# A change to a kernel

A Trainium2 kernel in raw Bass. Each change is traced through the code before it is run; then its result is given, and at the end why.

## The kernel

This version passes the check below. Parts that the changes do not touch are left out, as marked.

~~~python
from contextlib import ExitStack
import concourse.bass as bass
from concourse import mybir
ALU = mybir.AluOpType
ACT = mybir.ActivationFunctionType
AX = mybir.AxisListType.X
F32 = mybir.dt.float32
F32R = mybir.dt.float32r
BF16 = mybir.dt.bfloat16
I32 = mybir.dt.int32
P = 128
B = 8
T = 112
S2 = 375
D = 256
DC = D // P
R = B * T
CR = S2 // 3
EPS = 1e-5
HALF = R // 2
# ... lines 21 to 26 left out
class Memory:
# ... lines 28 to 33 left out
    def sb(self, name, shape, dt=F32):
        size = 1
        for n in shape[1:]:
            size *= n
        words = size if dt != BF16 else size // 2
        view = self.arena[0:shape[0], self.at:self.at + words]
        self.at += words + words % 2
        assert self.at <= self.words, (self.phase, name, self.at)
        if dt != F32:
            view = view.bitcast(dt)
        if len(shape) > 2:
            names = "abcd"[:len(shape) - 1]
            view = view.rearrange(f"p ({' '.join(names)}) -> p {' '.join(names)}",
                                  **dict(zip(names, shape[1:])))
        return view
    def rounded(self, name, shape):
        return self.ctx.enter_context(self.nc.sbuf_tensor(f"{self.phase}_{name}", shape, F32R))
    def ps(self, name, banks=1):
# ... lines 52 to 68 left out
def broadcast_rows(ap, rows):
    return bass.AP(tensor=ap.tensor, offset=ap.offset, ap=[[0, rows], *[list(d) for d in ap.ap]])
# ... lines 71 to 98 left out
class Normalized:
    def __init__(self, m, st, out, banks, twice=False, affine=None, place=None):
# ... lines 101 to 104 left out
        self.xn = place if place is not None else m.sb("n_xn", [T, B, D])
# ... lines 106 to 162 left out
def narrow_attention(nc, st, phase, io, wq, wk, wv, wo, qb, kb, vb, ob, group=None, mask=None, gate=0, next_twice=False, spare=None):
    x, ident, tg, banks = st["x"], st["ident"], st["tanh_g"], st["banks"]
    headmask = st["headmask"]
    H, W, KEYS, PAD, NC = 16, 16, S2, 378, 3
# ... lines 167 to 175 left out
    first = [("K", 0, 0), ("Q", 0, 0), ("K", 1, 0), ("Q", 1, 0), ("V", 0, 0), ("V", 1, 0)]
    first_bank = [7, 6, 5, 4, 7, 6]
    later = {8: ("Q", 0, 1), 16: ("Q", 1, 1)}
    for b in range(B):
        if b + 1 < B:
            for k, kind, arg in ((2, "K", 0), (3, "K", 1), (6, "V", 0), (7, "V", 1)):
# ... lines 182 to 188 left out
    place = {p: j for j, p in enumerate(ordered)}
    LAST = max(later) + 1
    def moved(p):
        return tuple(1 + sum(q[0] in kinds for q in ordered[:place[p]]) for kinds in ("KVO", "I", "Q"))
    with ExitStack() as ctx:
# ... lines 194 to 202 left out
        xs, qm = m.sb("xs", [P, DC, R]), m.sb("qm", [P, DC, 2, R])
# ... lines 204 to 215 left out
        if grouped:
            gp = [m.sb(f"gp{u}", [T, KEYS]) for u in range(2)]
            mk = [m.sb(f"mk{u}", [T, KEYS], I32) for u in range(2)]
# ... lines 219 to 221 left out
        psT, psO, psP = [banks[:, 4 + j, :] for j in range(2)], banks[:, 6, :], banks[:, 7, :]
# ... lines 223 to 280 left out
        def _(pool):
# ... lines 282 to 292 left out
            def expand(gg):
# ... lines 294 to 297 left out
                pool.tensor_copy(invx[gg % 2].rearrange("t (h w) -> t h w", w=W),
                                 inv[:, u, 8 * g:8 * g + 8].unsqueeze(2).to_broadcast([T, 8, W])
# ... lines 300 to 341 left out
        def _(pe):
            def piece(p, bank):
# ... lines 344 to 346 left out
                if kind == "K":
# ... lines 348 to 387 left out
            def scores(n):
                b, i, s = n // STEPS, n // 2 % 4, n % 2
                u, g, e = b % 2, i // 2, i % 2
                if n % STEPS == 0:
                    pe.wait_ge(piece_moved, moved(("K", 1, b))[0])
# ... lines 393 to 402 left out
            def turn(n):
                for s in range(2):
# ... lines 405 to 413 left out
                    for c in range(NC):
                        mm = pe.transpose(psT[s][0:SZ, c * T:(c + 1) * T], prob[n % 4 * 2 + s][:, SZ * c:SZ * c + SZ],
# ... lines 416 to 438 left out
            for j, p in enumerate(first):
                if p == ("K", 0, 0):
# ... lines 441 to 467 left out
        def _(dve):
            def evacuate(p, bank):
# ... lines 470 to 472 left out
                dve.wait_ge(piece_ready, place[p] + 1)
# ... lines 474 to 476 left out
                if kind == "K":
# ... lines 478 to 482 left out
                elif kind == "V":
                    for i, ch in enumerate(((0, 1), (2,))[arg]):
                        flat = v[u][:, ch, :, :].rearrange("k h w -> k (h w)")
                        dims = [list(d) for d in flat.ap]
                        dst = bass.AP(tensor=flat.tensor, offset=flat.offset,
                                      ap=[dims[0], [64, 8], [48, 2], [1, W]])
                        op = dve.tensor_tensor(dst, ps[0:SZ, D * i:D * i + D].rearrange("k (h e w) -> k h e w", e=2, w=W),
                                               vbs[0:SZ, :].rearrange("k (h e w) -> k h e w", e=2, w=W), ALU.add)
# ... lines 491 to 504 left out
            def maximum(n):
# ... lines 506 to 517 left out
                else:
                    dve.tensor_reduce(negmax[:, r, :], banks[0:T, j:j + 2, 0:KEYS], AX, ALU.max,
                                      negate=True).then_inc(max_ready, 2)
            def copy_turned(n):
# ... lines 522 to 524 left out
                dve.tensor_copy(probT[n % 4 * 2 + 1].rearrange("k c t -> k (c t)"), psT[1][0:SZ, 0:NC * T]
# ... lines 526 to 540 left out
            dve.tensor_reduce(qmask, headmask[:].rearrange("p (a e) -> p e a", e=2), AX, ALU.add
# ... lines 542 to 571 left out
        def _(act):
            def high_context(b):
                u = b % 2
                act.wait_ge(raw_loaded[u], 16 * (b // 2) + 16)
                if b > 1:
                    act.wait_ge(piece_ready, place["V", 1, b - 2] + 1)
# ... lines 578 to 593 left out
            def copy_turned(n):
# ... lines 595 to 597 left out
                act.copy(probT[n % 4 * 2].rearrange("k c t -> k (c t)"), psT[0][0:SZ, 0:NC * T]
                         ).then_inc(copied0, 1)
            def odd(p, bank):
                kind, arg, f = p
                act.wait_ge(piece_ready, place[p] + 1)
# ... lines 603 to 611 left out
            def spread(gg):
                act.wait_ge(piece_ready, place["I", gg % 2, gg // 2] + 1)
# ... lines 614 to 619 left out
            for z in (z for slot in kvT for z in slot):
# ... lines 621 to 644 left out
def wide_attention(nc, st, phase, xT, io, wq, wk, wv, wo, latent_gb, ctx_gb, gate=0):
    x, ident, tg, headmask, banks = st["x"], st["ident"], st["tanh_g"], st["headmask"], st["banks"]
    H, KEYS, NC = 16, S2 + T, 4
# ... lines 648 to 654 left out
    first = [("C", 0, 0), ("C", 1, 0), ("K", 0, 0), ("Q", 0, 0), ("K", 1, 0), ("Q", 1, 0), ("K", 2, 0), ("Q", 2, 0),
             ("V", 0, 0), ("V", 1, 0), ("V", 2, 0)]
    steps = []
    for n in range(PAIRS + 4):
        b, k, g = n // STEPS, n % STEPS, n + AHEAD
        keys = [("K", g % STEPS, g // STEPS)] if g < PAIRS else []
# ... lines 661 to 671 left out
    place = {p: j for j, p in enumerate(ordered)}
    with ExitStack() as ctx:
        rounded_words = 6 * DC * INNER + 4 * DC * EVEN + 2 * KR * EVEN + 2 * MC * HALF + 2 * DC * R
# ... lines 675 to 679 left out
        xs = [m.rounded(f"x_{k}", [P, DC, R]) for k in ("high", "low")]
# ... lines 681 to 698 left out
        psT, psO = [banks[:, 2 + s, :] for s in range(2)], [banks[:, 4 + j, :] for j in range(2)]
# ... lines 700 to 718 left out
        def wait_moved(eng, p):
            kinds, sem = ("CV", act_moved) if p[0] in "CV" else ("KQO", dve_moved)
            eng.wait_ge(sem, sum(z[0] in kinds for z in ordered[:place[p] + 1]))
        def wait_piece(eng, p):
            eng.wait_ge(piece_ready, place[p] + 1)
# ... lines 724 to 805 left out
        def _(pe):
            def piece(p):
                kind, arg, b = p
                z, j = kvT[b % 2], place[p]
# ... lines 810 to 817 left out
                elif kind == "K":
# ... lines 819 to 842 left out
            def scores(n):
                b, k = n // STEPS, n % STEPS
                wait_moved(pe, ("K", k, b))
# ... lines 846 to 855 left out
            def turn(n):
                for s in range(2):
# ... lines 858 to 860 left out
                    for c in range(NC):
                        mm = pe.transpose(psT[s][0:SZ, c * T:(c + 1) * T], prob[n % PR][s][:, SZ * c:SZ * c + SZ],
# ... lines 863 to 909 left out
        def _(dve):
            highs = [0]
            def evacuate(p):
                kind, arg, b = p
                ps = banks[:, 6 + place[p] % 2, :]
                wait_piece(dve, p)
                if kind == "K":
# ... lines 917 to 954 left out
            def maximum(n):
                dve.wait_ge(s_ready, n + 1)
                dve.tensor_reduce(negmax[:, n % 4, :], banks[0:T, 0:2, 0:KEYS], AX, ALU.max,
# ... lines 958 to 1011 left out
        def _(act):
            def evacuate(p):
                kind, arg, b = p
                ps = banks[:, 6 + place[p] % 2, :]
# ... lines 1016 to 1038 left out
            def copy_turned(n):
                for s in range(2):
                    act.wait_ge(t_ready, 2 * n + s + 1)
                    act.copy(probT[n % 2][s].rearrange("k c t -> k (c t)"), psT[s][0:SZ, 0:NC * T]
# ... lines 1043 to 1046 left out
            for z in (z for slot in kvT for z in slot):
# ... lines 1048 to 1076 left out
def single_attention(nc, st, phase, io, wq, wk, wv, gate=1):
    x, ident, tg, banks = st["x"], st["ident"], st["tanh_g"], st["banks"]
    NC = 3
    SCALE = 1.0 / 16
    ctxT, ctx_rows = io["ctxT"], io["ctx"]
    with ExitStack() as ctx:
        m = Memory(nc, ctx, st, phase, words=ARENA)
        mix = m.sb("mix", [P, DC, D])
        xs, qs = (m.sb(n, [P, DC, R]) for n in ("xs", "qs"))
# ... lines 1086 to 1092 left out
        psS, psT, psU, psV = ([banks[:, 2 * n + u, :] for u in range(2)] for n in range(4))
# ... lines 1094 to 1125 left out
        def _(pe):
# ... lines 1127 to 1144 left out
            def turn(b):
# ... lines 1146 to 1148 left out
                for c in range(NC):
                    mm = pe.transpose(psT[b % 2][0:CR, c * T:(c + 1) * T], prob[b % 2][:, CR * c:CR * c + CR],
# ... lines 1151 to 1204 left out
        def _(dve):
            def maximum(b):
                dve.wait_ge(s_ready, b + 1)
                dve.tensor_reduce(negmax[:, b:b + 1], psS[b % 2][0:T, 0:S2], AX, ALU.max, negate=True
# ... lines 1209 to 1246 left out
        def _(act):
# ... lines 1248 to 1257 left out
            def move_turned(b):
# ... lines 1259 to 1261 left out
                act.copy(probT[b % 2].rearrange("k c t -> k (c t)"), psT[b % 2][0:CR, 0:NC * T]).then_inc(t_moved, 1)
# ... lines 1263 to 1390 left out
def shift_ffn(nc, st, xT, io, gate=5):
    x, tg = st["x"], st["tanh_g"]
    with ExitStack() as ctx:
# ... lines 1394 to 1397 left out
        mixed = [m.sb(f"mixed{j}", [P, DC, R]) for j in range(2)]
        relu = m.sb("relu", [P, 4, HALF])
        kT = m.sb("kT", [P, DC, R])
# ... lines 1401 to 1486 left out
                act.activation(r[:, b, :], psR[b % 4][0:T, 0:D], ACT.Sigmoid).then_inc(r_done, 1)
CAP = 30.0
class Assignment:
    def __init__(self, m, st, xT, wgT, ps, size, blocks, late, gate=6):
        self.wgT, self.xT, self.st, self.gate = wgT, xT, st, gate
        self.size, self.blocks, self.late = size, blocks, late
        self.spans = (R + size - 1) // size
        self.E = E = wgT.shape[1]
        scratch = xT[:].rearrange("p c r -> p (c r)")
        self.at = 0
        def place(*shape):
            words = 1
            for n in shape:
                words *= n
            view = scratch[0:T, self.at:self.at + words]
            self.at += words
            names = "abcd"[:len(shape)]
            if len(shape) > 1:
                view = view.rearrange(f"t ({' '.join(names)}) -> t {' '.join(names)}", **dict(zip(names, shape)))
            return view
        (self.capped, self.shifted, self.e, self.p, self.eq1, self.w1, self.p2, self.eq2, self.w2,
         self.base) = (place(B, E) for n in range(10))
        self.over, self.before_more, self.picked = place(E, self.spans - 1), place(E, E), place(2, B, E)
        self.reached, self.inside = place(2 * B, blocks + 1), place(2 * B, blocks)
        assert self.at <= scratch.shape[1]
        self.wg = m.sb("r_wg", [P, DC, E])
        self.one = m.sb("r_one", [T, 2, B, E])
        self.rev, self.before = m.sb("r_rev", [T, B, E]), m.sb("r_before", [T, E, E])
        self.row_at, self.starts = m.sb("r_row_at", [T, size]), m.sb("r_starts", [T, blocks + 2])
        self.e_at, self.t_at, self.b_at = m.sb("r_e_at", [T, E]), m.sb("r_t_at", [T, 1]), m.sb("r_b_at", [T, 2 * B])
        self.upper, self.ones = m.sb("r_upper", [T, T], BF16), m.sb("r_ones", [T, T], BF16)
        self.upper_f = m.sb("r_upper_f", [T, T])
        self.sel = m.sb("r_sel", [T, B + 1, E], BF16)
        self.top, self.itop, self.max, self.sum, self.inv = (m.sb(f"r_{n}", [T, B]) for n in (
            "top", "itop", "max", "sum", "inv"))
        self.best, self.first = m.sb("r_best", [T, 2, B]), m.sb("r_first", [T, 2, B])
        self.more, self.start, self.last = (m.sb(f"r_{n}", [T, E]) for n in ("more", "start", "last"))
        self.slot, self.block_of, self.row = (m.sb(f"r_{n}", [T, 2 * B]) for n in ("slot", "block_of", "row"))
        self.row_b = m.sb("r_row_b", [T, size], BF16)
# ... lines 1526 to 1540 stand in the diff
         self.s_token_made, self.s_slot_made, self.s_weighted, self.s_parts_made, self.s_weights_listed,
         self.s_slot_weighted) = (m.sem(f"r_{n}") for n in (
             "loaded", "consts", "l_ready", "capped_done", "shifted_done", "e_done", "step", "sel_made", "counted",
             "expert_made", "hot_made", "listed", "token_made", "slot_made", "weighted", "parts_made", "weights_listed",
             "slot_weighted"))
        self.hot = None
    def sync(self, sp):
        sp.dma_start(self.wg[:], self.wgT.rearrange("(c p) e -> p c e", p=P)).then_inc(self.s_loaded, 16)
    def gpsimd(self, pool):
        E, s = self.E, self.s_consts
        def numbers(out, pattern, base=0, by_partition=0):
            pool.iota(out, pattern, base=base, channel_multiplier=by_partition,
                      allow_small_or_imprecise_dtypes=True).then_inc(s, 1)
        numbers(self.rev, [[0, B], [-1, E]], base=E)
        numbers(self.before, [[1, E], [-1, E]])
        numbers(self.upper_f, [[1, T]], by_partition=-1)
        numbers(self.row_at, [[1, self.size]])
        numbers(self.starts, [[self.size, self.blocks + 2]])
        numbers(self.e_at, [[1, E]])
# ... lines 1560 to 1572 stand in the diff
            for k in range(DC):
                mm = pe.matmul(self.psL[:, b, :], self.xT[:, k, b * T:(b + 1) * T], self.wg[:, k, :],
                               start=(k == 0), stop=(k == DC - 1))
        mm.then_inc(self.s_l_ready, 1)
    def tensor_count(self, pe):
        E = self.E
        pe.wait_ge(self.s_consts, self.CONSTS)
        pe.wait_ge(self.s_sel_made, 1)
        flat = self.sel.rearrange("t b e -> t (b e)")
        pe.matmul(self.psC, self.upper, flat, start=True, stop=False)
        for b in range(B):
            n = B - b
            mm = pe.matmul(self.psC[:, (b + 1) * E:(B + 1) * E].rearrange("t (n e) -> t n e", e=E), self.ones,
# ... lines 1586 to 1597 stand in the diff
        for n in range(2 * B):
            mm = pe.matmul(self.psW, self.hot[:, n, 0:P], self.weights[:, n].rearrange("t j h -> t (j h)"),
                           start=(n == 0), stop=(n == 2 * B - 1))
        mm.then_inc(self.s_weights_listed, 1)
    def scalar(self, act):
        act.wait_ge(self.s_l_ready, 1)
        act.activation(self.capped, self.psL, ACT.Tanh, scale=1.0 / CAP).then_inc(self.s_capped_done, 1)
        act.wait_ge(self.s_shifted_done, 1)
        act.activation(self.e, self.shifted, ACT.Exp, scale=CAP).then_inc(self.s_e_done, 1)
    def vector(self, dve):
        E, K, step = self.E, self.blocks, self.s_step
        count = [0]
        def stepped(op):
            op.then_inc(step, 1)
            count[0] += 1
        def settle():
            dve.wait_ge(step, count[0])
        def wide(c):
            return c.unsqueeze(2).to_broadcast([T, B, E])
        dve.wait_ge(self.s_consts, self.CONSTS)
        dve.wait_ge(self.s_capped_done, 1)
        stepped(dve.tensor_reduce(self.max, self.capped, AX, ALU.max))
        settle()
        dve.tensor_tensor(self.shifted, self.capped, wide(self.max), ALU.subtract).then_inc(self.s_shifted_done, 1)
        dve.wait_ge(self.s_e_done, 1)
        stepped(dve.tensor_reduce(self.sum, self.e, AX, ALU.add))
        settle()
        stepped(dve.reciprocal(self.inv, self.sum))
        settle()
        stepped(dve.tensor_tensor(self.p, self.e, wide(self.inv), ALU.mult))
        for k, (p, eq, w) in enumerate(((self.p, self.eq1, self.w1), (self.p2, self.eq2, self.w2))):
            settle()
            stepped(dve.tensor_reduce(self.best[:, k, :], p, AX, ALU.max))
            settle()
            stepped(dve.tensor_tensor(eq, p, wide(self.best[:, k, :]), ALU.is_equal))
            settle()
            stepped(dve.tensor_tensor(w, eq, self.rev, ALU.mult))
            settle()
            stepped(dve.tensor_reduce(self.first[:, k, :], w, AX, ALU.max))
            settle()
            stepped(dve.tensor_tensor(self.one[:, k], w, wide(self.first[:, k, :]), ALU.is_equal))
            settle()
            if k == 0:
                stepped(dve.scalar_tensor_tensor(self.p2, self.one[:, 0], -2.0, self.p, ALU.mult, ALU.add))
        dve.tensor_tensor(self.sel[:, 0:B, :], self.one[:, 0], self.one[:, 1], ALU.add).then_inc(self.s_sel_made, 1)
        stepped(dve.tensor_tensor(self.top, self.best[:, 0, :], self.best[:, 1, :], ALU.add))
        settle()
        stepped(dve.reciprocal(self.itop, self.top))
        settle()
        stepped(dve.tensor_tensor(self.best, self.best, self.itop.unsqueeze(1).to_broadcast([T, 2, B]), ALU.mult))
        settle()
        dve.tensor_scalar(self.best, self.best, self.st["tanh_g"][0:T, self.gate:self.gate + 1], None, ALU.mult
                          ).then_inc(self.s_weighted, 1)
        dve.wait_ge(self.s_counted, 1)
        total = self.psC[:, B * E:(B + 1) * E]
        stepped(dve.tensor_tensor(self.over, total.unsqueeze(2).to_broadcast([T, E, self.spans - 1]),
                                  self.starts[:, 1:self.spans].unsqueeze(1).to_broadcast([T, E, self.spans - 1]), ALU.is_gt))
        settle()
        stepped(dve.tensor_reduce(self.more, self.over, AX, ALU.add))
        settle()
        stepped(dve.tensor_tensor(self.before_more, self.before, self.more.unsqueeze(1).to_broadcast([T, E, E]), ALU.mult))
        settle()
        stepped(dve.tensor_reduce(self.start, self.before_more, AX, ALU.add))
        settle()
        stepped(dve.tensor_tensor(self.start, self.start, self.e_at, ALU.add))
        settle()
        stepped(dve.tensor_tensor(self.last, self.start, self.more, ALU.add))
        stepped(dve.scalar_tensor_tensor(self.base, self.start.unsqueeze(1).to_broadcast([T, B, E]), float(self.size),
                                         self.psC[:, 0:B * E].rearrange("t (b e) -> t b e", e=E), ALU.mult, ALU.add))
        settle()
        stepped(dve.tensor_tensor(self.passed, self.last[0:1, 0:E - 1].unsqueeze(1).to_broadcast([1, K, E - 1]),
                                  self.row_at[0:1, 0:K].unsqueeze(2).to_broadcast([1, K, E - 1]), ALU.is_lt))
        stepped(dve.tensor_tensor(self.picked, self.one, self.base.unsqueeze(1).to_broadcast([T, 2, B, E]), ALU.mult))
        settle()
        stepped(dve.tensor_reduce(self.expert_f, self.passed, AX, ALU.add))
# ... lines 1673 to 1679 stand in the diff
        stepped(dve.tensor_tensor(self.inside, self.reached[:, :, 0:K], self.reached[:, :, 1:K + 1], ALU.subtract))
        stepped(dve.tensor_reduce(self.block_of, self.reached[:, :, 1:K], AX, ALU.add))
        settle()
        stepped(dve.scalar_tensor_tensor(self.row, self.block_of, -float(self.size), self.slot, ALU.mult, ALU.add))
# ... lines 1684 to 1695 stand in the diff
        dve.wait_ge(self.s_weighted, 1)
        for j in range(3):
            stepped(dve.tensor_copy(self.part[j], whole))
            settle()
            if j < 2:
                stepped(dve.tensor_tensor(self.remain[j], whole, self.part[j], ALU.subtract))
                whole = self.remain[j]
                settle()
            dve.tensor_tensor(self.weights[:, :, j, :], self.inside[:, :, K - self.late:K],
# ... lines 1705 to 1710 stand in the diff
    x, ident = st["x"], st["ident"]
    E, _, I = io["L2_ffn_w1T"].shape
    IC = I // P
    SIZE = P
    BLOCKS = (2 * R + E * SIZE - 1) // SIZE
    LATE = 2
    HI = I // 2
    QC = HI // P
    SLAB = DC * I
# ... lines 1720 to 1726 stand in the diff
        down_w = [m.sb(f"down{u}", [P, IC, D]) for u in range(DOWN)]
        xs = [[m.rounded(f"x{u}_{k}", [P, DC, SIZE]) for k in ("high", "low")] for u in range(2)]
        hs = [m.sb(f"h{u}", [P, IC, SIZE]) for u in range(2)]
        raw_place = m.sb("raw", [P, RING * PART])
        raw = [raw_place[:, j * PART:(j + 1) * PART] for j in range(RING)]
        gel_place = m.sb("gel", [P, 4 * HI])
        gel, gated = ([gel_place[:, (2 * n + j) * HI:(2 * n + j + 1) * HI] for j in range(2)] for n in range(2))
        zeros = m.sb("zeros", [P, D])
        rows_place = m.sb("rows", [P, B * D])
        rows, ys = ([rows_place[:, (2 * n + j) * D:(2 * n + j + 1) * D] for j in range(2)] for n in range(2))
        got = raw_place[0:T, 0:2 * B * D].rearrange("t (k b d) -> t k b d", k=2, b=B)
        xn = rows_place[0:T, :].rearrange("t (b d) -> t b d", b=B)
        ps1, ps3, psH = ([m.ps(f"{n}_{j}") for j in range(2)] for n in ("ps1", "ps3", "psH"))
        psX, psY = m.ps("psX"), m.ps("psY")
        spread = xT[:].rearrange("p c r -> p (c r)").rearrange("p (h r) -> p h r", h=LATE)
        back = ps1 + ps3
        norm = Normalized(m, st, xT, ps1 + ps3, place=xn)
        follow = Following(m, st)
        st["powered"] = 0
        routing = Assignment(m, st, xT, io["L2_ffn_wgT"], psY, SIZE, BLOCKS, LATE)
        routing.hot = gel_place[0:T, :].bitcast(BF16)[:, 0:2 * B * SIZE].rearrange("t (n s) -> t n s", n=2 * B)
        raw_loaded = [m.sem(f"raw_loaded{j}") for j in range(RING)]
        w_high, w_low_pool, w_low_dve = m.sem("w_high"), m.sem("w_low_pool"), m.sem("w_low_dve")
        rows_loaded, y_stored = ([m.sem(f"{n}{j}") for j in range(2)] for n in ("rows_loaded", "y_stored"))
        got_loaded = [m.sem(f"got_loaded{b}") for b in range(B)]
        x_stored, x_turned, x_high, x_low = (m.sem(n) for n in ("x_stored", "x_turned", "x_high", "x_low"))
        up_ready, gel_done, gated_done = m.sem("up_ready"), m.sem("gel_done"), m.sem("gated_done")
        h_turned, h_moved = m.sem("h_turned"), m.sem("h_moved")
        down_loaded = [m.sem(f"down_loaded{j}") for j in range(DOWN)]
        y_ready, y_moved, late_moved, added, finished = (m.sem(n) for n in (
            "y_ready", "y_moved", "late_moved", "added", "finished"))
        zeroed, zeros_stored, placed, spread_made, back_ready = (m.sem(n) for n in (
            "zeroed", "zeros_stored", "placed", "spread_made", "back_ready"))
        block = ctx.enter_context(nc.Block())
        def rounded_parts(k, i):
            return [w[:, i % 2, :, i // 2 * HI:(i // 2 + 1) * HI] for w in up_w[k % 2]]
        def raw_part(k, i):
            return raw[(4 * k + i) % RING].rearrange("p (c i) -> p c i", c=DC)
        def wait_low(eng, k, i):
            if k:
                eng.wait_ge(w_low_dve, 4 * (k - 1) + i + 1)
            else:
                eng.wait_ge(w_low_pool, i + 1)
        def low_weights(eng, k, i, parts=1):
            high, rest = rounded_parts(k, i)
            whole = raw_part(k, i)
            eng.wait_ge(w_high, 4 * k + i + 1)
            c = whole.shape[1] // parts
            for j in range(parts):
                part = slice(j * c, (j + 1) * c)
                op = eng.tensor_tensor(rest[:, part, :], whole[:, part, :], high[:, part, :].bitcast(F32), ALU.subtract)
            op.then_inc(w_low_dve if k else w_low_pool, 1)
        @block.sync
        def _(sp):
            def load_up(k, e):
                for i, z in enumerate(("L2_ffn_w1T", "L2_ffn_w3T") * 2):
                    n = 4 * k + i
                    if n >= RING:
                        wait_low(sp, (n - RING) // 4, (n - RING) % 4)
                    whole = io[z][bass.ds(e, 1)].rearrange("e (c p) i -> p (e c) i", p=P)
                    sp.dma_start(raw_part(k, i), whole[:, :, i // 2 * HI:(i // 2 + 1) * HI]
                                 ).then_inc(raw_loaded[n % RING], 16)
            def load_down(k, e):
                if k >= DOWN:
# ... lines 1791 to 1808 stand in the diff
            for k in range(1, BLOCKS):
                e = sp.value_load(routing.expert[0:1, k:k + 1], min_val=0, max_val=E - 1)
                load_up(k, e)
# ... lines 1812 to 1822 stand in the diff
                if k > 1:
                    pool.wait_ge(x_turned, k - 1)
# ... lines 1825 to 1830 stand in the diff
            for i in range(4):
                low_weights(pool, 0, i, 2)
            pool.wait_ge(x_stored, 16)
            pool.wait_ge(norm.turned, 2 * DC)
            pool.wait_ge(routing.s_token_made, 1)
            gather(0)
            gather(1)
            pool.wait_ge(routing.s_slot_weighted, 1)
# ... lines 1839 to 1855 stand in the diff
                pe.wait_ge(rows_loaded[k % 2], 16 * (k // 2 + 1))
                if k:
                    pe.wait_ge(x_low, k)
                for c in range(DC):
                    mm = pe.transpose(psX[:, c * P:(c + 1) * P], rows[k % 2][:, c * P:(c + 1) * P], ident[:])
                mm.then_inc(x_turned, 1)
            def up(k, j):
                n = 2 * k + j
                if j == 0:
                    pe.wait_ge(x_low, k + 1)
                if n > 1:
                    pe.wait_ge(gated_done, n - 1)
                for s, ps in enumerate((ps1, ps3)):
                    wait_low(pe, k, 2 * j + s)
                    for c in range(DC):
                        mm = split_product(pe, ps[n % 2], [z[:, c, :] for z in xs[k % 2]],
                                           [w[:, s, c, j * HI:(j + 1) * HI] for w in up_w[k % 2]],
                                           start=(c == 0), stop=(c == DC - 1))
                mm.then_inc(up_ready, 1)
            def turn_hidden(n):
                pe.wait_ge(gated_done, n + 1)
                if n > 1:
                    pe.wait_ge(h_moved, n - 1)
                for c in range(QC):
                    mm = pe.transpose(psH[n % 2][:, c * P:(c + 1) * P], gated[n % 2][:, c * P:(c + 1) * P], ident[:])
                mm.then_inc(h_turned, 1)
            def down(k):
                pe.wait_ge(h_moved, 2 * k + 2)
                pe.wait_ge(down_loaded[k % DOWN], 16 * (k // DOWN + 1))
                if k > BLOCKS - LATE:
                    pe.wait_ge(late_moved, k - (BLOCKS - LATE))
                elif k:
                    pe.wait_ge(y_moved, k)
                else:
                    pe.wait_ge(routing.s_slot_weighted, 1)
                for c in range(IC):
                    mm = pe.matmul(psY[:, 0:D], hs[k % 2][:, c, :], down_w[k % DOWN][:, c, :],
                                   start=(c == 0), stop=(c == IC - 1))
                mm.then_inc(y_ready, 1)
            norm.tensor(pe)
            norm.wait(pe)
            routing.tensor_logits(pe)
            routing.tensor_count(pe)
            routing.tensor_lists(pe)
            routing.tensor_weights(pe)
            turn(0)
            for k in range(BLOCKS):
                up(k, 0)
                if k:
                    turn_hidden(2 * k - 1)
                if k + 1 < BLOCKS:
                    turn(k + 1)
                up(k, 1)
                if k:
                    down(k - 1)
                turn_hidden(2 * k)
            turn_hidden(2 * BLOCKS - 1)
# ... lines 1913 to 1926 stand in the diff
                n = 4 * k + i
                act.wait_ge(raw_loaded[n % RING], 16 * (n // RING + 1))
                if k > 1:
                    act.wait_ge(up_ready, 2 * (k - 2) + i // 2 + 1)
                act.copy(rounded_parts(k, i)[0], raw_part(k, i)).then_inc(w_high, 1)
            def high_rows(k):
                act.wait_ge(x_turned, k + 1)
                if k > 1:
                    act.wait_ge(up_ready, 2 * (k - 1))
                act.copy(xs[k % 2][0][:].rearrange("p c s -> p (c s)"), psX[:, 0:D]).then_inc(x_high, 1)
            def gelu(n):
                act.wait_ge(up_ready, n + 1)
                if n > 1:
                    act.wait_ge(gated_done, n - 1)
                act.activation(gel[n % 2], ps1[n % 2], ACT.Gelu).then_inc(gel_done, 1)
            def move_hidden(n):
                k, j = n // 2, n % 2
                act.wait_ge(h_turned, n + 1)
                if k > 1 and j == 0:
                    act.wait_ge(y_ready, k - 1)
                act.copy(hs[k % 2][:, QC * j:QC * (j + 1), :].rearrange("p c s -> p (c s)"), psH[n % 2]
                         ).then_inc(h_moved, 1)
            def move_late(h):
                k = BLOCKS - LATE + h
                act.wait_ge(y_ready, k + 1)
                act.wait_ge(y_stored[k % 2], 16 * (k // 2))
                act.copy(ys[k % 2], psY[:, 0:D]).then_inc(late_moved, 1)
            split(0, 0)
            split(0, 1)
            split(0, 2)
            split(0, 3)
            routing.scalar(act)
            high_rows(0)
            for k in range(BLOCKS):
                more = k + 1 < BLOCKS
                gelu(2 * k)
                if k:
                    move_hidden(2 * k - 1)
                if more:
                    high_rows(k + 1)
                    split(k + 1, 0)
                    split(k + 1, 1)
                gelu(2 * k + 1)
                if more:
                    split(k + 1, 2)
                    split(k + 1, 3)
                else:
                    move_late(0)
                move_hidden(2 * k)
            move_hidden(2 * BLOCKS - 1)
            move_late(1)
        @block.vector
        def _(dve):
            def low_rows(k):
                dve.wait_ge(x_high, k + 1)
                high, rest = (z[:].rearrange("p c s -> p (c s)") for z in xs[k % 2])
                dve.tensor_tensor(rest, psX[:, 0:D], high.bitcast(F32), ALU.subtract).then_inc(x_low, 1)
            def gate(n):
                dve.wait_ge(gel_done, n + 1)
                if n > 1:
                    dve.wait_ge(h_turned, n - 1)
                dve.tensor_tensor(gated[n % 2], ps3[n % 2], gel[n % 2], ALU.mult).then_inc(gated_done, 1)
            def tokens():
                dve.wait_ge(placed, LATE)
                for h in range(LATE):
                    at = BLOCKS - LATE + h
                    dve.tensor_scalar(spread[:, h, :], spread[:, h, :], routing.token_f[:, 0, at:at + 1],
                                      routing.slot_weight[:, h:h + 1], ALU.is_equal, ALU.mult).then_inc(spread_made, 1)
            def move(k):
                dve.wait_ge(y_ready, k + 1)
                if k > 1:
# ... lines 1998 to 2004 stand in the diff
                    dve.scalar_tensor_tensor(x[:, b, :], got[:, k, b, :], routing.best[:, k, b:b + 1], x[:, b, :],
                                             ALU.mult, ALU.add).then_inc(added, 1)
            def returned(b):
                dve.wait_ge(back_ready, b // 2 + 1)
                dve.wait_ge(added, 2 * b + 2)
                dve.tensor_tensor(x[:, b, :], back[b // 2][0:T, D * (b % 2):D * (b % 2) + D], x[:, b, :], ALU.add
                                  ).then_inc(finished, 1)
            norm.vector_statistics(dve)
            norm.vector_output(dve)
            routing.vector(dve)
            low_rows(0)
            for k in range(BLOCKS):
                more = k + 1 < BLOCKS
                gate(2 * k)
                if k == 1:
                    tokens()
                if more:
                    low_rows(k + 1)
                    low_weights(dve, k + 1, 0)
                    low_weights(dve, k + 1, 1)
                gate(2 * k + 1)
                if more:
                    low_weights(dve, k + 1, 2)
                    if k:
                        move(k - 1)
                    low_weights(dve, k + 1, 3)
            dve.wait_ge(routing.s_weighted, 1)
            gathered(0)
            gathered(1)
            for b in range(B):
                if b + 2 < B:
                    gathered(b + 2)
                returned(b)
                if b:
                    dve.wait_ge(finished, b)
                    follow.row(dve, b - 1)
ROUND = 1.5 * 2.0 ** 23
class QuantizedWeights:
    QUARTERS = 4
# ... lines 2044 to 2079 left out
    def vector(self, dve, ps, tg):
        dve.tensor_reduce(self.total, ps[:, 0:4].rearrange("p (k h) -> p k h", h=2), AX, ALU.add).then_inc(self.step, 1)
# ... lines 2082 to 2107 left out
def quantized_ffn(nc, st, qw, out, gate=7):
# ... lines 2109 to 2112 left out
    with ExitStack() as ctx:
# ... lines 2114 to 2143 left out
        def _(pool):
            def diagonal(place, undo, b, undone, sem, busy):
# ... lines 2146 to 2148 left out
                pool.tensor_scalar(place[b % 2], ident[0:T, 0:T], undo[:, b:b + 1], None, ALU.mult).then_inc(sem, 1)
# ... lines 2150 to 2271 left out
        def _(dve):
            def rows(b):
# ... lines 2274 to 2282 left out
                dve.tensor_reduce(top1[:, one], hh, AX, ALU.max, apply_absolute_value=True).then_inc(h_step, 1)
# ... lines 2284 to 2301 left out
            def scaled(b):
# ... lines 2303 to 2307 left out
                dve.tensor_reduce(top2[:, one], zz, AX, ALU.max, apply_absolute_value=True).then_inc(z_step, 1)
# ... lines 2309 to 2337 left out
def flamingo_program(nc, io, out, layers=range(8)):
    with ExitStack() as ctx:
        def sb(name, shape):
            return ctx.enter_context(nc.sbuf_tensor(name, shape, F32))
        st = dict(x=sb("x", [T, B, D]), ident=sb("ident", [P, P]), tanh_g=sb("tanh_g", [P, 8]),
                  headmask=sb("headmask", [P, 8]),
                  banks=ctx.enter_context(nc.psum_tensor("banks", [P, 8, 512], F32)),
# ... lines 2345 to 2347 left out
        xT = sb("xT", [P, DC, R])
# ... lines 2349 to 2389 left out
def kernel(**inputs):
# ... lines 2391 to 2396 left out
    io = {name: nc.dram_tensor(f"in_{name}", a.shape, _mybir.dt.from_np(a.dtype), kind="ExternalInput").ap()
          for name, a in arrays.items()}
    out = nc.dram_tensor("out_x", (B, T, D), _mybir.dt.float32, kind="ExternalOutput").ap()
# ... lines 2400 to 2402 left out
~~~

## The check

Each version is built for the chip and then run in the instruction-level simulator with its race detector on. The run must end, and the outputs must be finite and agree with the reference within bounds. A version can fail by a data race, a semaphore race, a deadlock, NaN or inf, wrong values, a read of memory that it has not written, or a refusal by the build. The simulator fills memory that was never written with NaN and refuses most reads of bytes that still belong to an earlier tile.

## Change 1, to the kernel above

~~~diff
--- before.py
+++ after.py
@@ -1526,15 +1526,16 @@
         self.part = [m.sb(f"r_part{j}", [T, 2 * B], BF16) for j in range(3)]
         self.remain = [m.sb(f"r_remain{j}", [T, 2 * B]) for j in range(2)]
         self.weights, self.slot_weight = m.sb("r_weights", [T, 2 * B, 3, late], BF16), m.sb("r_slot_weight", [P, late])
-        self.slot_index = m.sb("r_slot_index", [T, 2 * B], I32)
         self.passed, self.expert_f = m.sb("r_passed", [1, blocks, E - 1]), m.sb("r_expert_f", [1, blocks])
         self.expert = m.sb("r_expert", [1, blocks], I32)
-        self.lists = m.sb("r_lists", [T, 2 * B, 2, blocks], BF16)
+        self.lists = m.sb("r_lists", [T, 2 * B, 3, blocks], BF16)
+        self.empty, self.place = m.sb("r_empty", [P, blocks]), m.sb("r_place", [P, blocks])
+        self.target = m.sb("r_target", [P, blocks], I32)
         self.token_f = m.sb("r_token_f", [P, size // P, blocks])
         self.token = m.sb("r_token", [P, size // P, blocks], I32)
         self.psL = ps[0:T, 0:B * E].rearrange("p (b e) -> p b e", e=E)
         self.psC = ps[0:T, B * E:2 * B * E + E]
-        self.psT = ps[:, 256:256 + size // P * 2 * blocks]
+        self.psT = ps[:, 256:256 + 3 * blocks]
         self.psW = ps[:, 384:384 + 3 * late]
         (self.s_loaded, self.s_consts, self.s_l_ready, self.s_capped_done, self.s_shifted_done, self.s_e_done,
          self.s_step, self.s_sel_made, self.s_counted, self.s_expert_made, self.s_hot_made, self.s_listed,
@@ -1560,13 +1561,14 @@
         numbers(self.t_at, [[0, 1]], base=1, by_partition=1)
         numbers(self.b_at, [[0, 2], [T, B]])
         pool.memset(self.ones, 1.0).then_inc(s, 1)
+        pool.memset(self.lists[:, 0:B, 2, :], 0.0).then_inc(s, 1)
         pool.memset(self.sel[:, B, :], 0.0).then_inc(s, 1)
         pool.wait_ge(s, 3)
         pool.tensor_scalar(self.before, self.before, 0.5, None, ALU.is_ge).then_inc(s, 1)
         pool.tensor_scalar(self.upper, self.upper_f, 0.5, None, ALU.is_ge).then_inc(s, 1)
         pool.wait_ge(s, 4)
         pool.tensor_copy(self.row_b, self.row_at).then_inc(s, 1)
-    CONSTS = 13
+    CONSTS = 14
     def tensor_logits(self, pe):
         pe.wait_ge(self.s_loaded, 16)
         for b in range(B):
@@ -1586,12 +1588,10 @@
                            self.sel[:, b, :].unsqueeze(1).to_broadcast([T, n, E]), start=False, stop=(b == B - 1))
         mm.then_inc(self.s_counted, 1)
     def tensor_lists(self, pe):
-        W = 2 * self.blocks
-        for h in range(self.size // P):
-            for n in range(2 * B):
-                pe.wait_ge(self.s_hot_made, n + 1)
-                mm = pe.matmul(self.psT[:, h * W:(h + 1) * W], self.hot[:, n, P * h:P * h + P],
-                               self.lists[:, n].rearrange("t s k -> t (s k)"), start=(n == 0), stop=(n == 2 * B - 1))
+        for n in range(2 * B):
+            pe.wait_ge(self.s_hot_made, n + 1)
+            mm = pe.matmul(self.psT, self.hot[:, n, 0:P], self.lists[:, n].rearrange("t s k -> t (s k)"),
+                           start=(n == 0), stop=(n == 2 * B - 1))
         mm.then_inc(self.s_listed, 1)
     def tensor_weights(self, pe):
         pe.wait_ge(self.s_parts_made, 3)
@@ -1673,7 +1673,6 @@
         stepped(dve.tensor_reduce(self.slot.rearrange("t (k b) -> t k b", k=2), self.picked, AX, ALU.add))
         settle()
         dve.tensor_copy(self.expert, self.expert_f).then_inc(self.s_expert_made, 1)
-        dve.tensor_copy(self.slot_index, self.slot).then_inc(self.s_slot_made, 1)
         stepped(dve.tensor_tensor(self.reached, self.slot.unsqueeze(2).to_broadcast([T, 2 * B, K + 1]),
                                   self.starts[:, 0:K + 1].unsqueeze(1).to_broadcast([T, 2 * B, K + 1]), ALU.is_ge))
         settle()
@@ -1684,12 +1683,13 @@
         stepped(dve.tensor_tensor(self.lists[:, :, 0, :], self.inside,
                                   self.b_at.unsqueeze(2).to_broadcast([T, 2 * B, K]), ALU.mult))
         stepped(dve.tensor_scalar(self.lists[:, :, 1, :], self.inside, self.t_at, None, ALU.mult))
+        stepped(dve.tensor_copy(self.lists[:, B:2 * B, 2, :], self.inside[:, B:2 * B, :]))
         settle()
         for n in range(2 * B):
             dve.tensor_scalar(self.hot[:, n, :], self.row_b, self.row[:, n:n + 1], None, ALU.is_equal
                               ).then_inc(self.s_hot_made, 1)
         dve.wait_ge(self.s_listed, 1)
-        stepped(dve.tensor_reduce(self.token_f, self.psT.rearrange("p (h s k) -> p h k s", s=2, k=K), AX, ALU.add))
+        stepped(dve.tensor_reduce(self.token_f, self.psT[:, 0:2 * K].rearrange("p (h s k) -> p h k s", s=2, k=K), AX, ALU.add))
         settle()
         dve.tensor_scalar(self.token, self.token_f, -1.0, 0.0, ALU.add, ALU.max).then_inc(self.s_token_made, 1)
         whole = self.best.rearrange("t k b -> t (k b)")
@@ -1705,6 +1705,12 @@
                               self.part[j].unsqueeze(2).to_broadcast([T, 2 * B, self.late]), ALU.mult
                               ).then_inc(self.s_parts_made, 1)
         dve.wait_ge(self.s_weights_listed, 1)
+        stepped(dve.tensor_scalar(self.empty, self.token_f[:, 0, :], 0.0, 2.0 * R + 1, ALU.is_equal, ALU.mult))
+        stepped(dve.scalar_tensor_tensor(self.place, self.psT[:, 2 * K:3 * K], float(R), self.token_f[:, 0, :],
+                                         ALU.mult, ALU.add))
+        settle()
+        dve.scalar_tensor_tensor(self.target, self.place, -1.0, self.empty, ALU.add, ALU.add
+                                 ).then_inc(self.s_slot_made, 1)
         dve.tensor_reduce(self.slot_weight, self.psW.rearrange("p (j h) -> p h j", j=3), AX, ALU.add
                           ).then_inc(self.s_slot_weighted, 1)
 def sparse_ffn(nc, st, xT, io):
@@ -1720,7 +1726,7 @@
     PART = SLAB // 2
     RING, DOWN = 12, 3
     rows_dram = nc.dram_tensor("f2_rows", (R, D), F32).ap()
-    y_dram = nc.dram_tensor("f2_y", (BLOCKS * SIZE, D), F32).ap()
+    y_dram = nc.dram_tensor("f2_y", (2 * R + 1, D), F32).ap()
     with ExitStack() as ctx:
         m = Memory(nc, ctx, st, "f2", words=ARENA - 8 * SLAB - 4 * DC * SIZE)
         up_w = [[m.rounded(f"up{u}_{k}", [P, 2, DC, I]) for k in ("high", "low")] for u in range(2)]
@@ -1791,18 +1797,11 @@
                     sp.wait_ge(y_ready, k - DOWN + 1)
                 sp.dma_start(down_w[k % DOWN][:], io["L2_ffn_w2T"][bass.ds(e, 1)].rearrange("e (c p) d -> p (e c) d", p=P)
                              ).then_inc(down_loaded[k % DOWN], 16)
-            def store(k):
-                sp.wait_ge(y_moved, k + 1)
-                sp.dma_start(y_dram[k * SIZE:(k + 1) * SIZE, :], ys[k % 2]).then_inc(y_stored[k % 2], 16)
             routing.sync(sp)
             load_up(0, 0)
             load_down(0, 0)
             sp.wait_ge(norm.xn_done, B)
             sp.dma_start(rows_dram.rearrange("(b t) d -> t b d", b=B), xn).then_inc(x_stored, 16)
-            sp.wait_ge(zeroed, 1)
-            sp.dma_start(y_dram[(BLOCKS - LATE) * SIZE:BLOCKS * SIZE, :].rearrange("(h p) d -> p h d", p=P),
-                         bass.AP(tensor=zeros.tensor, offset=zeros.offset,
-                                 ap=[list(zeros.ap[0]), [0, LATE], list(zeros.ap[1])])).then_inc(zeros_stored, 16)
             sp.wait_ge(routing.s_expert_made, 1)
             sp.wait_ge(rows_loaded[0], 16)
             last = None
@@ -1812,11 +1811,14 @@
                 if k > 1:
                     load_down(k - 1, last)
                 last = e
-                if 3 < k and k - 4 < BLOCKS - LATE:
-                    store(k - 4)
             load_down(BLOCKS - 1, last)
-            for k in range(BLOCKS - 4, BLOCKS - LATE):
-                store(k)
+            wait_low(sp, BLOCKS - 1, 3)
+            sp.wait_ge(zeros_stored, 16 * LATE)
+            for j in range(2):
+                sp.wait_ge(y_stored[j], 16 * ((BLOCKS - LATE + 1 - j) // 2))
+            for b in range(B):
+                sp.dma_start(got[:, :, b, :], y_dram[0:2 * R, :].rearrange("(k b t) d -> t k b d", k=2, b=B)[:, :, b, :]
+                             ).then_inc(got_loaded[b], 16)
         @block.gpsimd
         def _(pool):
             def gather(k):
@@ -1825,6 +1827,12 @@
                 pool.indirect_dma_start(rows[k % 2], None, rows_dram,
                                         bass.IndirectOffsetOnAxis(routing.token[:, 0, k:k + 1], 0)
                                         ).then_inc(rows_loaded[k % 2], 16)
+            def store(k):
+                pool.wait_ge(y_moved, k + 1)
+                if k:
+                    pool.wait_ge(y_stored[(k - 1) % 2], 16 * ((k - 1) // 2 + 1))
+                pool.indirect_dma_start(y_dram, bass.IndirectOffsetOnAxis(routing.target[:, k:k + 1], 0), ys[k % 2], None
+                                        ).then_inc(y_stored[k % 2], 16)
             norm.gpsimd_power(pool)
             routing.gpsimd(pool)
             pool.memset(zeros, 0.0).then_inc(zeroed, 1)
@@ -1839,17 +1847,19 @@
             for h in range(LATE):
                 pool.iota(spread[:, h, :], [[1, R]], base=1, channel_multiplier=0,
                           allow_small_or_imprecise_dtypes=True).then_inc(placed, 1)
+            pool.wait_ge(routing.s_slot_made, 1)
+            for h in range(LATE):
+                if h:
+                    pool.wait_ge(zeros_stored, 16 * h)
+                pool.indirect_dma_start(y_dram, bass.IndirectOffsetOnAxis(
+                    routing.target[:, BLOCKS - LATE + h:BLOCKS - LATE + h + 1], 0), zeros, None).then_inc(zeros_stored, 16)
+            pool.wait_ge(zeros_stored, 16 * LATE)
             for k in range(2, BLOCKS):
                 gather(k)
-            pool.wait_ge(zeros_stored, 16)
-            wait_low(pool, BLOCKS - 1, 3)
-            for j in range(2):
-                pool.wait_ge(y_stored[j], 16 * ((BLOCKS - LATE + 1 - j) // 2))
-            for b in range(B):
-                for k in range(2):
-                    pool.indirect_dma_start(got[:, k, b, :], None, y_dram,
-                                            bass.IndirectOffsetOnAxis(routing.slot_index[:, B * k + b:B * k + b + 1], 0)
-                                            ).then_inc(got_loaded[b], 16)
+                if k > 3:
+                    store(k - 4)
+            for k in range(BLOCKS - 4, BLOCKS - LATE):
+                store(k)
         @block.tensor
         def _(pe):
             def turn(k):
@@ -1913,14 +1923,13 @@
             down(BLOCKS - 1)
             pe.wait_ge(spread_made, LATE)
             pe.wait_ge(gated_done, 2 * BLOCKS)
-            for b in range(B):
-                for h in range(LATE):
-                    if b == 0:
-                        pe.wait_ge(late_moved, h + 1)
+            for h in range(LATE):
+                pe.wait_ge(late_moved, h + 1)
+                for b in range(B):
                     mm = pe.matmul(back[b // 2][0:T, D * (b % 2):D * (b % 2) + D], spread[:, h, b * T:(b + 1) * T],
                                    ys[(BLOCKS - LATE + h) % 2], start=(h == 0), stop=(h == LATE - 1))
-                if b % 2:
-                    mm.then_inc(back_ready, 1)
+                    if h == LATE - 1 and b % 2:
+                        mm.then_inc(back_ready, 1)
         @block.scalar
         def _(act):
             def split(k, i):
@@ -1998,7 +2007,7 @@
                     dve.wait_ge(y_stored[k % 2], 16 * (k // 2))
                 dve.tensor_copy(ys[k % 2], psY[:, 0:D]).then_inc(y_moved, 1)
             def gathered(b):
-                dve.wait_ge(got_loaded[b], 32)
+                dve.wait_ge(got_loaded[b], 16)
                 for k in range(2):
                     if k:
                         dve.wait_ge(added, 2 * b + 1)
~~~

### Trace

**Step 1. Hunks in order.**
- Buffers: `slot_index` goes. `lists` grows to `[T, 2B, 3, blocks]` BF16. `empty`, `place` and `target` are added. `psT` becomes columns 256 to 256+3·blocks of `psY`.
- Pool constants: a memset of `lists[:, 0:B, 2, :]`, and `CONSTS` is 14.
- `tensor_lists`: one group of 16 matmuls over 3K columns.
- Vector: the `slot_index` copy goes, the third list is filled, and `target` is computed with `s_slot_made`.
- `y_dram`: now 2R+1 rows.
- SP: stores and the zero DMA go, and eight `got` loads are added.
- Pool: scatters through `store(k)` and two zero scatters replace the `got` gathers.
- PE: the `back` matmuls run h outside b.
- DVE: `got_loaded` threshold is 16.

**Step 2. Constants.** Increments are rev, before, upper_f, row_at, starts, e_at, t_at and b_at (8), ones 9, lists 10, sel 11, before 12, upper 13, row_b 14. That matches `CONSTS = 14`. The new memset sits after the first four, so `wait_ge(s, 3)` and `wait_ge(s, 4)` keep their meaning. DVE writes lists only after `s_consts` 14, and its part B:2B is disjoint.

**Step 3. Is the third list ready for PE?** The copy reads `inside`, settled earlier; `settle()` follows it, then come the `s_hot_made` increments. PE waits for each n+1. E is not printed, but BLOCKS = (1792+128E−1)//128 = 13+E. With E = 8, K = 21 and psT is 256:319, below psW at 384. The new arena words number a few hundred for that E; the total cannot be formed.

**Step 4. Late read of psT.** `place` reads `psT[:, 2K:3K]` after `s_weights_listed`, when `tensor_weights` has run with a start in the same bank. The Trainium skill's PSUM page says that a start clears bits and leaves data, so the values remain. The next PE write to psY, `down(0)`, waits on `s_slot_weighted`, raised after the settled `place`. No bank conflict arises here.

**Step 5. Target values.** For a filled row, token_f = bT+t+1, so target = kR+bT+t. For an empty row, place = 0 and empty = 1793, so target = 1792 = 2R, the added spare row. Repeated writes of row 2R lose nothing that is read. Float values are exact and the output is I32. Both addends are settled, and Pool waits for `s_slot_made`.

**Step 6. Stores and slots (K = 21).** Pool runs k = 2..20 with stores 0..16, then `range(17, 19)`. Store 0 needs y_moved 1. Store 9 needs y_moved 10 and y_stored[0] ≥ 80, made by stores 0, 2, 4, 6 and 8. Store 18 needs y_stored[1] ≥ 144, nine stores. SP waits 16·10 and 16·9, which match. `move_late(0)` at k = 19 needs 144 and `move_late(1)` needs 160; both are reached.

Can Pool and DVE block each other? `move(m)` needs store(m−2), which comes after gather(m+2), which needs x_turned m+1; turn(m) runs in PE trip m−1. Store m−2 itself needs y_moved m−1, already made. This closes without a cycle.

**Step 7. Final loads.** Every pair (choice, token) has one slot, so the stores and zero scatters together write rows 0..2R−1. SP waits for `zeros_stored` 32 and both y_stored totals. `got` lies on the raw ring, and `wait_low(sp, BLOCKS - 1, 3)` covers its last users. Source and destination are both `[T, 2, D]`; one DMA gives 16, matching `wait_ge(got_loaded[b], 16)`.

**Step 8. Waits removed with the SP zero block.** The old SP code had `sp.wait_ge(zeroed, 1)` before reading `zeros`. Its replacement on Pool reads `zeros` as the source of an indirect DMA. Does Pool wait for `zeroed`?

Pool's printed order is `pool.memset(zeros, 0.0).then_inc(zeroed, 1)`, four `low_weights`, waits on x_stored, norm.turned and s_token_made, gather(0), gather(1), wait s_slot_weighted, two iotas, wait s_slot_made, then the scatter. Line numbers 1828 to 1838 are all printed, so no hidden wait fits. No line waits on `zeroed` any more.

**Step 9. Does another wait imply it?** A chain must leave Pool after the memset and return before the scatter.
- Increments of Pool after the memset are w_low_pool, rows_loaded and placed.
- w_low_pool is read by PE in `up(0, …)`, which comes after `routing.tensor_weights`, so s_slot_weighted does not depend on it.
- rows_loaded is read by SP before its expert loads and by PE in `turn(0)`, also after the lists.
- placed is read in `tokens()` in DVE's trip k = 1, after routing.
- s_token_made and s_slot_made rest on `s_consts` 14, whose increments all precede `memset(zeros)`.
- w_high, x_stored and norm.turned come from ACT, SP and PE work that waits for none of those three in the printed lines.

Nothing returns to Pool. Program order remains, and the Trainium skill's GPSIMD page states that completion does not hold back the next Pool instruction and that a reader of partitions written by another core needs the semaphore. The scatter DMA reads all 128 partitions of `zeros`, and no wait or explicit drain orders it behind the memset. The kernel's own code waits on `s` before Pool reads what Pool wrote. The first zero scatter therefore races with the memset.

**Step 10. The `back` matmuls.** Two b share a bank: columns 0:256 and 256:512. Trip h = 0, b = 0 starts; b = 1 starts and clears the whole bank's bits. At h = 1, b = 0 with start false finds clear bits and overwrites, so the h = 0 sum of every even b is lost. Odd b accumulates properly. The lost sum is nonzero only if block BLOCKS−2 holds tokens. With E = 8, that needs at least 20 used blocks against roughly 18 expected. Otherwise slot_weight is 0 and zero is lost. E and the draw are not printed, so this fault is real but may be numerically silent.

**Step 11. Weighing.** The index arithmetic, counts and final loads close. Two faults remain: the unordered read of `zeros`, present in every run and met early, and the interleaved PSUM groups, whose effect on the values depends on routing and comes at the end. The forecast is a data race on `zeros` between Pool's memset and the scatter DMA. The main doubt is whether the detector treats a Pool DMA as ordered behind Pool's own memset.

Verdict before the run: it fails with a data race (chance of passing: 22 in 100).

### Result

The version failed with a data race.

~~~text
RaceCondition: Single-core race (core 0)
READ(f2_arena) without proper synchronization with prior op WRITE(f2_arena) which is Pool instruction #386, but this READ is only synchronized with Pool instructions through #385. The current op is SDMA packets on SWDGE queue 0 (qPoolDynamic) engines 0,1,2,3,4,5,6,7,8,9,10,11,12,13,14,15 (#2 on engine 0).
Prior Instruction I-10714 :  PL Memset out=[dt.float32@f2_arena_set+22528:[[29592, 128], [1, 256]]] mode=Const constant=0  update:S[f2_zeroed]++1
Current Instruction I-10742 :  PL DMACopy out=[dt.float32@f2_y_set:[[256, 1793], [1, 256]]] in=[dt.float32@f2_arena_set+22528:[[29592, 128], [1, 256]], dt.int32@f2_arena_set+26615:[[29592, 128], [1, 1]], R[Pool_last_index_10740]] queue=qPoolDynamic mode=Copy oob_is_err=True cce_op=AluOpType.bypass single_packet=False ant_dge_precooked=False  update:S[f2_zeros_stored]+=16
~~~

## Trying a fix

Steps 8 and 9 found this fault: Pool memset #386 (I-10714, `zeroed`) against the first zero scatter I-10742, synchronized only through #385. The scatter needs a wait on `zeroed`. The patch also mends the PSUM groups of step 10, which share banks while open.

~~~diff
--- before.py
+++ after.py
@@ -1849,4 +1849,5 @@
                           allow_small_or_imprecise_dtypes=True).then_inc(placed, 1)
             pool.wait_ge(routing.s_slot_made, 1)
+            pool.wait_ge(zeroed, 1)
             for h in range(LATE):
                 if h:
@@ -1924,11 +1925,12 @@
             pe.wait_ge(spread_made, LATE)
             pe.wait_ge(gated_done, 2 * BLOCKS)
-            for h in range(LATE):
-                pe.wait_ge(late_moved, h + 1)
-                for b in range(B):
-                    mm = pe.matmul(back[b // 2][0:T, D * (b % 2):D * (b % 2) + D], spread[:, h, b * T:(b + 1) * T],
-                                   ys[(BLOCKS - LATE + h) % 2], start=(h == 0), stop=(h == LATE - 1))
-                    if h == LATE - 1 and b % 2:
-                        mm.then_inc(back_ready, 1)
+            for u in range(2):
+                for h in range(LATE):
+                    pe.wait_ge(late_moved, h + 1)
+                    for b in range(u, B, 2):
+                        mm = pe.matmul(back[b // 2][0:T, D * (b % 2):D * (b % 2) + D], spread[:, h, b * T:(b + 1) * T],
+                                       ys[(BLOCKS - LATE + h) % 2], start=(h == 0), stop=(h == LATE - 1))
+                        if h == LATE - 1 and b % 2:
+                            mm.then_inc(back_ready, 1)
         @block.scalar
         def _(act):
~~~

The wait orders both zero scatters behind the memset, whose increment needs nothing later, so no deadlock arises. Even groups now finish before odd groups start in each bank, with four `back_ready` increments in the old bank order. The remaining risk is a fault hidden by the early stop: the many writes to spare row 2R within one scatter, or the final loads into `got`. The printed waits seem to cover those. Chance of passing: 77 in 100.

The patched version passed the check.

The run confirms that the wait on `zeroed` ends the race; the patched version was not run on a chip. The wait cures the fault. The regrouped `back` matmuls follow the PSUM rule, but no run tested that hunk alone. With them odd b at h = 0 also waits for the second `late_moved`. No wait covers the repeated writes of row 2R within one scatter; as the text before the run has it, they lose nothing that is read, because SP loads only `y_dram[0:2 * R, :]`.

## Why change 1 failed

The Trainium skill's GPSIMD page says that completion gates what waits on the semaphore and does not hold back the next Pool instruction; the deciding rule here is that a DMA that Pool issues is not ordered behind Pool's own earlier memset without a wait or an explicit drain. Before the change `sp.wait_ge(zeroed, 1)` protected the read of `zeros`.

The increment follows the completed write, so one wait before the loop covers both zero scatters.

Harm on a chip is unclear: no wait orders the two, yet eight subtractions (four `low_weights` calls of two parts each), two gathers, two iotas and waits on other engines lie between. Not run.

The trace in hindsight. The forecast before the first run was right. Steps 8 and 9 decided it: step 8 listed the wait lost with SP's zero block, and step 9 found no chain leaving Pool after the memset and returning before the scatter. The result also settles step 11's doubt: the checker does not order a Pool DMA behind Pool's memset.

Step 9 leaves out one reader of `w_low_pool`: SP in `load_up(3, e)`, through `wait_low`. It comes after SP's wait on `s_expert_made` and nothing that Pool waits for before the scatter depends on it, so the conclusion holds. Step 9 covers the norm code only as far as it is printed. Steps 3, 6 (through K = 21) and 10 assume E = 8, which is not printed, and step 10's "roughly 18 expected" is an estimate.

Step 10's second fault is real by the PSUM page: the start for odd b clears the bank's bits, so even b loses its h = 0 sum. The patched version does not have it, because both trips of h for every even b come before the first start of an odd b. Whether the fault alone would change values was not run.

To carry over. When a DMA moves from one queue to another, list the waits deleted with the old issue and find each one's replacement, even where the new issuer is the engine that wrote the source: Pool's program order does not cover its DMA reading its own memset.
